# A change to a kernel

A Trainium2 kernel in Tile. Each change is traced through the code before it is run; then its result is given, and at the end why.

## The inputs

From the reference program:

~~~python
kernel_name = 'mk_adj_ffn_d2_adj_256_076f19'
~~~

The reference program's inputs, by name, type and shape:

~~~text
x: float32 [2708, 256]
adj: float32 [2708, 2708]
L0_gnn_weight: float32 [256, 256]
L0_gnn_conv_weight1: float32 [256, 1]
L0_gnn_conv_weight2: float32 [256, 1]
L0_gnn_bias: float32 [256]
L0_ffn_ln1_w: float32 [256]
L0_ffn_ln2_w: float32 [256]
L0_ffn_wq: float32 [256, 256]
L0_ffn_wk: float32 [128, 256]
L0_ffn_wv: float32 [128, 256]
L0_ffn_wo: float32 [256, 256]
L0_ffn_router_w: float32 [8, 256]
L0_ffn_w1: float32 [8, 682, 256]
L0_ffn_w2: float32 [8, 256, 682]
L0_ffn_w3: float32 [8, 682, 256]
L1_gnn_W: float32 [256, 256]
L1_gnn_b: float32 [256]
L1_gnn_S: float32 [512]
L1_ffn_router_w: float32 [8, 256]
L1_ffn_w1: float32 [8, 682, 256]
L1_ffn_w2: float32 [8, 256, 682]
L1_ffn_w3: float32 [8, 682, 256]
~~~

## The kernel

This version passes the check below. Parts that the changes do not touch are left out, as marked.

~~~python
from contextlib import ExitStack
import numpy as np
import concourse.bass as bass
import concourse.tile as tile
from concourse import mybir
from concourse._compat import with_exitstack
from concourse.masks import make_causal_mask, make_identity
F32 = mybir.dt.float32
# ... lines 9 to 14 stand in the diff
C = 256
KC = C // P
NT = (N + P - 1) // P
GW = 512
GROUPS = [(c, min(GW, N - c)) for c in range(0, N, GW)]
NH, NKV, HD = 4, 2, 64
NREP = NH // NKV
# ... lines 22 to 51 stand in the diff
    for i, w in enumerate((w_gnn0, w_gnn1)):
        wt = const.tile([P, KC, C], F32, name=f"wg{i}")
        nc.scalar.dma_start(out=wt, in_=w.rearrange("(k p) c -> p k c", p=P))
        wg.append(wt)
    brow = const.tile([P, 2, C], F32, name="brow")
    nc.scalar.dma_start(out=brow.rearrange("p a c -> p (a c)"), in_=bias_rows.to_broadcast([P, 2 * C]))
    rw = []
    for i, w in enumerate((r0, r1)):
        wt = const.tile([P, KC, NE], F32, name=f"rw{i}")
        nc.scalar.dma_start(out=wt, in_=w.rearrange("(k p) e -> p k e", p=P))
        rw.append(wt)
    ident = const.tile([P, P], F32, name="ident")
    make_identity(nc, ident)
    offdiag = const.tile([P, P], F32, name="offdiag")
    nc.vector.tensor_scalar(offdiag, ident, -1.0, 1.0, ALU.mult, ALU.add)
    mhalf = const.tile([P, 1], F32, name="mhalf")
    nc.gpsimd.memset(mhalf, -0.5)
# ... lines 69 to 74 stand in the diff
        rs = small.tile([P, 1], F32, tag="prs", name="prs")
        nc.gpsimd.tensor_tensor(out=rs[:r], in0=v[:r], in1=mhalf[:r], op=ALU.pow)
        return rs
    def layernorm(dst, src, r):
        st = small.tile([P, nc.vector.BN_STATS_DIM], F32, tag="st", name="st")
        nc.vector.bn_stats(out=st[:r], in_=src)
        mv = small.tile([P, nc.vector.BN_AGGR_DIM], F32, tag="mv", name="mv")
        nc.vector.bn_aggr(out=mv[:r], in_=st[:r])
        rs = power_mhalf(mv[:r, 1:2], r, 1.0, 1e-5)
        nc.vector.tensor_scalar(dst, src, mv[:r, 0:1], rs[:r], ALU.subtract, ALU.mult)
    def rmsnorm(dst, src, r):
        sq = rowp.tile([P, C], F32, tag="sq", name="sq")
        ss = small.tile([P, 1], F32, tag="ss", name="ss")
        nc.vector.scalar_tensor_tensor(sq[:r], src, 1.0, src, ALU.mult, ALU.mult, accum_out=ss[:r])
        rs = power_mhalf(ss[:r], r, 1.0 / C, 1e-6)
        nc.vector.tensor_scalar(dst, src, rs[:r], None, ALU.mult)
    def transpose_row(dst, src, r, psum, weight=None):
        pt = psum.tile([P, KC, P], F32, tag="tr", name="pt")
        for k in range(KC):
            nc.tensor.transpose(pt[:, k, :r], src[:r, k * P:(k + 1) * P], ident[:r, :r])
        if weight is None:
            nc.scalar.copy(dst, pt[:, :, :r])
        else:
# ... lines 98 to 104 stand in the diff
            keep = s.enter_context(tc.tile_pool(name=f"gkeep{layer}", bufs=1))
            adjp = s.enter_context(tc.tile_pool(name=f"adjp{layer}", bufs=3))
            h = keep.tile([P, NT, C], F32, name=f"h{layer}")
            dst_row = keep.tile([P, N], F32, name=f"dst_row{layer}")
            src_col = keep.tile([P, NT], F32, name=f"src_col{layer}")
            def load_adj(t):
                a = adjp.tile([P, N], F32, tag="adj", name=f"adj{layer}_{t}")
                nc.sync.dma_start(out=a[:rows(t)], in_=adj[t * P:t * P + rows(t), :])
                return a
            ahead = [load_adj(t) for t in range(2)]
            with tc.tile_pool(name=f"gprep{layer}", bufs=1) as prep, \
                    tc.tile_pool(name=f"gps{layer}", bufs=2, space=PSUM) as ps:
                xnT = prep.tile([P, KC, N], F32, name="xnT")
                hT = prep.tile([P, KC, N], F32, name="hT")
                vb = prep.tile([P, KC, P], F32, name="vb")
                for k in range(KC):
                    nc.vector.tensor_copy(vb[:, k, :], vec[:, v_dst + k:v_dst + k + 1].to_broadcast([P, P]))
                for t in range(NT):
                    r = rows(t)
                    xn = rowp.tile([P, C], F32, tag="xn", name="xn")
                    layernorm(xn[:r], X[:r, t, :], r)
                    transpose_row(xnT[:, :, t * P:t * P + r], xn, r, ps)
                psc = ps.tile([P, NT], F32, tag="psc", name="psc", bufs=1)
                for c0, wd in GROUPS:
                    for co in range(KC):
                        ph = ps.tile([P, GW], F32, tag="ph", name="ph")
                        for k in range(KC):
                            nc.tensor.matmul(ph[:, :wd], w[:, k, co * P:(co + 1) * P], xnT[:, k, c0:c0 + wd],
                                             start=(k == 0), stop=(k == KC - 1))
                        if layer == 0:
                            nc.scalar.copy(hT[:, co, c0:c0 + wd], ph[:, :wd])
                        else:
                            nc.scalar.activation(hT[:, co, c0:c0 + wd], ph[:, :wd], AF.Identity,
                                                 bias=vec[:, V_B1 + co:V_B1 + co + 1])
                    for t in range(c0 // P, (c0 + wd + P - 1) // P):
                        r = rows(t)
                        pn = ps.tile([P, C], F32, tag="pn", name="pn", bufs=1)
                        for k in range(KC):
                            nc.tensor.matmul(pn[:r], xnT[:, k, t * P:t * P + r], w[:, k, :],
                                             start=(k == 0), stop=(k == KC - 1))
                        if layer == 0:
                            nc.vector.tensor_copy(h[:r, t, :], pn[:r])
                        else:
                            nc.vector.tensor_tensor(h[:r, t, :], pn[:r], brow[:r, 1, :], ALU.add)
                        for k in range(KC):
                            nc.tensor.matmul(psc[:r, t:t + 1], hT[:, k, t * P:t * P + r],
                                             vec[:, v_src + k:v_src + k + 1],
                                             start=(k == 0), stop=(k == KC - 1))
                    pb = ps.tile([P, GW], F32, tag="pb", name="pb", bufs=1)
                    for k in range(KC):
                        nc.tensor.matmul(pb[:, :wd], vb[:, k, :], hT[:, k, c0:c0 + wd],
                                         start=(k == 0), stop=(k == KC - 1))
                    nc.vector.tensor_copy(dst_row[:, c0:c0 + wd], pb[:, :wd])
                nc.vector.tensor_copy(src_col[:, :NT - 1], psc[:, :NT - 1])
                r = rows(NT - 1)
                nc.vector.tensor_copy(src_col[:r, NT - 1:], psc[:r, NT - 1:])
            with tc.tile_pool(name=f"gwork{layer}", bufs=3) as work, \
                    tc.tile_pool(name=f"gpt{layer}", bufs=4) as ptp, \
                    tc.tile_pool(name=f"gps2{layer}", bufs=3, space=PSUM) as ps, \
                    tc.tile_pool(name=f"gpo{layer}", bufs=2, space=PSUM) as pso:
                def softmax_row(t, a):
                    r = rows(t)
                    u = work.tile([P, N], F32, tag="u", name=f"u{layer}_{t}")
                    nc.scalar.activation(u[:r], dst_row[:r], AF.Identity, bias=src_col[:r, t:t + 1])
                    slope = 0.2 if layer == 0 else 0.01
                    nc.vector.scalar_tensor_tensor(u[:r], u[:r], slope, u[:r], ALU.mult, ALU.max)
                    if layer == 1:
                        nc.vector.tensor_scalar(a[:r], a[:r], 0.0, NEG, ALU.is_equal, ALU.mult)
                        nc.vector.tensor_tensor(a[:r, t * P:t * P + r], a[:r, t * P:t * P + r],
                                                offdiag[:r, :r], ALU.mult)
                    nc.vector.tensor_tensor(u[:r], u[:r], a[:r], ALU.add)
                    nm = small.tile([P, 1], F32, tag="nm", name="nm")
                    nc.vector.tensor_reduce(nm[:r], u[:r], AX.X, ALU.max, negate=True)
                    sm = small.tile([P, 1], F32, tag="sm", name="sm")
                    nc.scalar.activation(u[:r], u[:r], AF.Exp, bias=nm[:r], accum_out=sm[:r])
                    ri = small.tile([P, 1], F32, tag="ri", name="ri")
                    nc.vector.reciprocal(ri[:r], sm[:r])
                    if layer == 1:
                        nc.vector.tensor_scalar(ri[:r], ri[:r], -1.0, None, ALU.mult)
                    return u, ri
                def aggregate(t, u):
                    r = rows(t)
                    po = pso.tile([P, C], F32, tag="po", name="po")
                    def product(j0, pT):
                        for j in range(j0, min(j0 + 4, NT)):
                            nc.tensor.matmul(po[:r], pT[:rows(j), j - j0, :r], h[:rows(j), j, :],
                                             start=(j == 0), stop=(j == NT - 1))
                    last = None
                    for b, j0 in enumerate(range(0, NT, 4)):
                        js = range(j0, min(j0 + 4, NT))
                        pt = ps.tile([P, 4, P], F32, tag="pt", name="pt")
                        pT = ptp.tile([P, 4, P], F32, tag="pT", name="pT")
                        for j in js:
                            nc.tensor.transpose(pt[:rows(j), j - j0, :r], u[:r, j * P:j * P + rows(j)],
                                                ident[:r, :r])
                        full = sum(rows(j) == P for j in js)
                        if b % 2:
                            nc.vector.tensor_copy(pT[:, :full, :r], pt[:, :full, :r])
                        else:
                            nc.scalar.copy(pT[:, :full, :r], pt[:, :full, :r])
                        if full < len(js):
                            q = rows(NT - 1)
                            nc.vector.tensor_copy(pT[:q, full, :r], pt[:q, full, :r])
                        if last is not None:
                            product(*last)
                        last = (j0, pT)
                    product(*last)
                    return po
                def finish(t, po, ri):
                    r = rows(t)
                    xt = X[:r, t, :]
                    if layer == 0:
                        nc.vector.scalar_tensor_tensor(xt, po[:r], ri[:r], xt, ALU.mult, ALU.add)
                        nc.gpsimd.tensor_tensor(out=xt, in0=xt, in1=brow[:r, 0, :], op=ALU.add)
                    else:
                        z = rowp.tile([P, C], F32, tag="z", name="z")
                        nc.vector.tensor_scalar(z[:r], po[:r], ri[:r], 88.0, ALU.mult, ALU.min)
                        nc.scalar.activation(z[:r], z[:r], AF.Exp)
                        nc.vector.tensor_scalar(z[:r], z[:r], 1.0, None, ALU.add)
                        nc.vector.reciprocal(z[:r], z[:r])
                        nc.gpsimd.tensor_tensor(out=xt, in0=xt, in1=z[:r], op=ALU.add)
                nxt = softmax_row(0, ahead[0])
                for t in range(NT):
                    cur = nxt
                    if t + 2 < NT:
                        ahead.append(load_adj(t + 2))
                    if t + 1 < NT:
# ... lines 232 to 238 stand in the diff
            kT = ap.tile([HA, NKV, N], F32, name="kT")
            V = ap.tile([P, NT, NKV, HA], F32, name="V")
            wo_sb = ap.tile([HA, NH, C], F32, name="wo_sb")
            nc.vector.memset(wo_sb[0:1], 0.0)
            nc.scalar.dma_start(out=wo_sb[1:HA], in_=wo.rearrange("(h d) c -> d h c", d=HD))
            ones = ap.tile([1, HA], F32, name="ones")
            nc.vector.memset(ones, 1.0)
            cmask = ap.tile([P, P], F32, name="cmask")
            make_causal_mask(nc, cmask, mask_val=NEG)
            cmaskT = ap.tile([P, P], F32, name="cmaskT")
            nc.gpsimd.memset(cmaskT, 0.0)
            nc.gpsimd.affine_select(out=cmaskT, in_=cmaskT, compare_op=ALU.is_ge, fill=NEG, base=0,
                                    pattern=[[1, P]], channel_multiplier=-1)
            nc.vector.memset(qT[:, NT - 1, :, :], 0.0)
            nc.vector.memset(V[:, :, :, 0:1], 1.0)
            with tc.tile_pool(name="af", bufs=2) as af, \
                    tc.tile_pool(name="afp", bufs=1, space=PSUM) as afp, \
                    tc.tile_pool(name="afs", bufs=3, space=PSUM) as afs:
                tb = af.tile([P, NT, 2 * HD], F32, name="tb", bufs=1)
                nc.scalar.dma_start(out=tb, in_=tab.rearrange("p (t d) -> p t d", t=NT))
                wq_sb = af.tile([P, KC, 2 * C], F32, name="wq_sb", bufs=1)
                nc.scalar.dma_start(out=wq_sb, in_=wqkv.rearrange("(k p) d -> p k d", p=P))
                def front(t):
                    r = rows(t)
                    layernorm(XB[:r, t, :], X[:r, t, :], r)
                    hn = rowp.tile([P, C], F32, tag="xn", name="hn")
                    rmsnorm(hn[:r], XB[:r, t, :], r)
                    hT = af.tile([P, KC, P], F32, tag="hT", name="hTt")
                    transpose_row(hT[:, :, :r], hn, r, afp, V_LN1)
                    pq = afp.tile([P, 2 * C], F32, tag="qkv", name="pq")
                    for k in range(KC):
                        nc.tensor.matmul(pq[:r], hT[:, k, :r], wq_sb[:, k, :],
                                         start=(k == 0), stop=(k == KC - 1))
                    nqk = NH + NKV
                    z = pq[:r, :nqk * HD].rearrange("p (h d) -> p h d", d=HD)
                    half = HD // 2
                    def over(a, b):
                        return tb[:r, t, a:b].unsqueeze(1).to_broadcast([r, nqk, b - a])
                    ra = af.tile([P, nqk, HD], F32, tag="ra", name="ra")
                    rb = af.tile([P, nqk, HD], F32, tag="rb", name="rb")
                    nc.vector.tensor_tensor(ra[:r], z, over(0, HD), ALU.mult)
                    nc.vector.tensor_tensor(rb[:r, :, :half], z[:, :, half:], over(HD, HD + half), ALU.mult)
                    nc.vector.tensor_tensor(rb[:r, :, half:], z[:, :, :half], over(HD + half, 2 * HD), ALU.mult)
                    nc.scalar.copy(V[:r, t, :, 1:], pq[:r, nqk * HD:].rearrange("p (h d) -> p h d", d=HD))
                    qk = af.tile([P, nqk, HA], F32, tag="qk", name="qk")
                    nc.gpsimd.memset(qk[:, :NH, 0:1], 0.0)
                    nc.gpsimd.memset(qk[:, NH:, 0:1], 1.0)
                    nc.gpsimd.tensor_tensor(out=qk[:r, :, 1:], in0=ra[:r], in1=rb[:r], op=ALU.add)
                    pqT = afp.tile([HA, NH, P], F32, tag="pqT", name="pqT")
                    for i in range(NH):
                        nc.tensor.transpose(pqT[:, i, :r], qk[:r, i, :], ident[:r, :r])
                    nc.scalar.copy(qT[:, t, :, :r], pqT[:, :, :r])
                    pkT = afp.tile([HA, NKV, P], F32, tag="pkT", name="pkT")
                    for i in range(NKV):
                        nc.tensor.transpose(pkT[:, i, :r], qk[:r, NH + i, :], ident[:r, :r])
                    nc.scalar.copy(kT[:, :, t * P:t * P + r], pkT[:, :, :r])
                def row_max(t):
                    r = rows(t)
                    end = t * P + r
                    chunks = [(c, min(GW, end - c)) for c in range(0, end, GW)]
                    mx = small.tile([P, NH, len(GROUPS)], F32, tag="mx", name="mx")
                    for i in range(NH):
                        for n, (c0, wd) in enumerate(chunks):
# ... lines 302 to 304 left out
                            if c0 + wd == end:
                                d = sc[:r, wd - r:wd]
                                nc.vector.tensor_tensor(d, d, cmask[:r, :r], ALU.add)
                            nc.vector.tensor_reduce(mx[:r, i, n:n + 1], sc[:r, :wd], AX.X, ALU.max)
                    nm = small.tile([P, NH], F32, tag="nmh", name="nmh")
                    nc.vector.tensor_reduce(nm[:r], mx[:r, :, :len(chunks)], AX.X, ALU.max, negate=True)
                    pm = afp.tile([1, NH, P], F32, tag="pm", name="pm")
                    for i in range(NH):
                        nc.tensor.transpose(pm[:, i, :r], nm[:r, i:i + 1], ident[:r, :r])
                    nc.vector.tensor_copy(qT[0:1, t, :, :r], pm[:, :, :r])
                for t in range(NT):
                    front(t)
                    if t:
                        row_max(t - 1)
                row_max(NT - 1)
            with tc.tile_pool(name="ab", bufs=2) as ab, \
                    tc.tile_pool(name="abe", bufs=4) as abe, \
                    tc.tile_pool(name="abs", bufs=3, space=PSUM) as abs_, \
                    tc.tile_pool(name="abo", bufs=2, space=PSUM) as abo, \
                    tc.tile_pool(name="abm", bufs=1, space=PSUM) as abm:
                W2 = NREP * P
                for t0 in range(0, NT, 2):
                    yT = ab.tile([HA, NKV, 2, NREP, P], F32, tag="yT", name="yT")
                    for g in range(NKV):
                        o = abo.tile([HA, 2 * W2], F32, tag="o", name="o")
                        nb = t0 + 2
                        def value(sb, e):
                            nc.tensor.matmul(o, V[:rows(sb), sb, g, :], e[:rows(sb)],
                                             start=(sb == 0), stop=(sb == nb - 1))
                        last = None
                        for sb in range(nb):
                            r = rows(sb)
                            c0 = W2 if sb == t0 + 1 else 0
                            heads = qT[:, t0 + (sb == t0 + 1):t0 + 2, g * NREP:(g + 1) * NREP, :]
                            st = abs_.tile([P, 2 * W2], F32, tag="st", name="stt")
                            nc.tensor.matmul(st[:r, c0:], kT[:, g, sb * P:sb * P + r], heads,
                                             start=True, stop=True)
                            if sb >= t0:
                                d = st[:r, c0:c0 + W2].rearrange("p (h c) -> p h c", h=NREP)
                                nc.vector.tensor_tensor(
                                    d, d, cmaskT[:r].unsqueeze(1).to_broadcast([r, NREP, P]), ALU.add)
                            e = abe.tile([P, 2 * W2], F32, tag="e", name="e")
                            if c0:
                                nc.gpsimd.memset(e[:r, :c0], 0.0)
                            nc.scalar.activation(e[:r, c0:], st[:r, c0:], AF.Exp, scale=1.0 / HD ** 0.5)
                            if last is not None:
                                value(*last)
                            last = (sb, e)
                        value(*last)
                        osb = ab.tile([HA, 2 * W2], F32, tag="osb", name="osb")
                        nc.scalar.copy(osb, o)
                        ri = ab.tile([1, 2 * W2], F32, tag="rio", name="rio")
                        nc.vector.reciprocal(ri, osb[0:1])
                        bc = abm.tile([HA, 2 * W2], F32, tag="bc", name="bc")
                        nc.tensor.matmul(bc, ones, ri, start=True, stop=True)
                        nc.vector.tensor_tensor(yT[:, g].rearrange("d j h c -> d (j h c)"), osb, bc, ALU.mult)
                    for j in range(2):
                        t = t0 + j
                        r = rows(t)
                        pw = abm.tile([P, C], F32, tag="pw", name="pw", bufs=2)
                        for i in range(NH):
                            nc.tensor.matmul(pw[:r], yT[:, i // NREP, j, i % NREP, :r], wo_sb[:, i, :],
# ... lines 367 to 396 stand in the diff
        nc.vector.reciprocal(sm, sm)
        tt(p, p, over(sm), ALU.mult)
        def best(q):
            top = narrow()
            red(top, q, AX.X, ALU.max)
            at = wide()
            tt(at, q, over(top), ALU.is_equal)
            tt(at, at, revb, ALU.mult)
            first = narrow()
            red(first, at, AX.X, ALU.max)
            hot = wide()
            tt(hot, revb, over(first), ALU.is_equal)
            return top, hot
        p1, hot1 = best(p)
        rest = wide()
        nc.vector.scalar_tensor_tensor(rest, hot1, -2.0, p, ALU.mult, ALU.add)
        p2, hot2 = best(rest)
        den = narrow()
# ... lines 415 to 502 stand in the diff
    c, s = np.cos(f), np.sin(f)
    tab = np.concatenate([c, c, -s, s], axis=1).astype(np.float32)
    return np.ascontiguousarray(tab.reshape(NT, P, 2 * HD).transpose(1, 0, 2).reshape(P, -1))
def kernel(**inputs):
    import concourse.bacc as bacc
    from concourse.bass_utils import run_bass_kernel_spmd
    a = {k: np.asarray(v) for k, v in inputs.items()}
    def col(v):
        return v.reshape(KC, P).T
    S = a["L1_gnn_S"]
    arrays = {
        "x": a["x"],
        "adj": a["adj"],
        "vecs": np.concatenate([
            col(a["L0_gnn_conv_weight1"]), col(a["L0_gnn_conv_weight2"]), col(S[:C]), col(S[C:]),
            col(a["L1_gnn_b"]), col(a["L0_ffn_ln1_w"]), col(a["L0_ffn_ln2_w"])], axis=1),
        "bias_rows": np.concatenate([a["L0_gnn_bias"], a["L1_gnn_b"]])[None, :],
        "tab": _rope_table(),
        "w_gnn0": a["L0_gnn_weight"],
        "w_gnn1": a["L1_gnn_W"].T,
        "wqkv": np.concatenate([a["L0_ffn_wq"], a["L0_ffn_wk"], a["L0_ffn_wv"]], axis=0).T,
# ... lines 524 to 527 left out
    for i in range(2):
        for n in ("w1", "w3"):
# ... lines 530 to 533 left out
    args = {k[3:]: nc.dram_tensor(k, v.shape, mybir.dt.from_np(v.dtype), kind="ExternalInput").ap()
            for k, v in arrays.items()}
    out = nc.dram_tensor("out", (N, C), F32, kind="ExternalOutput").ap()
# ... lines 537 to 540 left out
~~~

## The check

Each version is built for the chip and then run in the instruction-level simulator with its race detector on. The run must end, and the outputs must be finite and agree with the reference within bounds. A version can fail by a data race, a semaphore race, a deadlock, NaN or inf, wrong values, a read of memory that it has not written, or a refusal by the build. The simulator fills memory that was never written with NaN and refuses most reads of bytes that still belong to an earlier tile. Tile gives a tile its slot at its first write; tiles of one tag take their slots in the order in which the code first writes them, while other ready work may be reordered; a deadlock over slots is found when the kernel is built.

## Change 1, to the kernel above

~~~diff
--- before.py
+++ after.py
@@ -9,6 +9,8 @@
 AF = mybir.ActivationFunctionType
 ALU = mybir.AluOpType
 AX = mybir.AxisListType
+I32 = mybir.dt.int32
+PE, SP = mybir.EngineType.PE, mybir.EngineType.SP
 PSUM = bass.MemoryType.PSUM
 P = 128
 N = 2708
@@ -22,30 +24,26 @@
 HA = HD + 1
 NE = 8
 HID = 682
-HP = 114
-NHC = (HID + HP - 1) // HP
+NHC = (HID + P - 1) // P
+HH = HID // 2
+CAP = NT * P
+ROW = 268
+NS = (2 * N + NE * (P - 1)) // P
 NEG = -1e30
 V_C1, V_C2, V_SS, V_SD, V_B1, V_LN1, V_LN2 = range(0, 14, 2)
 def rows(t):
     return min(P, N - t * P)
 def hid_rows(k):
-    return min(HP, HID - k * HP)
+    return min(P, HID - k * P)
 @with_exitstack
 def adj_ffn_kernel(ctx, tc, x, adj, vecs, bias_rows, tab, w_gnn0, w_gnn1, wqkv, wo,
                    r0, r1, w1_0, w3_0, w2_0, w1_1, w3_1, w2_1, out):
     nc = tc.nc
     const = ctx.enter_context(tc.tile_pool(name="const", bufs=1))
     resid = ctx.enter_context(tc.tile_pool(name="resid", bufs=1))
-    wpool = ctx.enter_context(tc.tile_pool(name="wpool", bufs=2))
     small = ctx.enter_context(tc.tile_pool(name="small", bufs=4))
     rowp = ctx.enter_context(tc.tile_pool(name="rowp", bufs=3))
-    X = resid.tile([P, NT, C], F32, name="X")
-    for a in range(0, NT - 1, 7):
-        nc.sync.dma_start(
-            out=X[:, a:a + 7, :],
-            in_=x[a * P:(a + 7) * P, :].rearrange("(t p) c -> p t c", p=P),
-        )
-    nc.sync.dma_start(out=X[:rows(NT - 1), NT - 1, :], in_=x[(NT - 1) * P:, :])
+    XR = resid.tile([P, NT, ROW], F32, name="XR")
     vec = const.tile([P, 14], F32, name="vec")
     nc.scalar.dma_start(out=vec, in_=vecs)
     wg = []
@@ -69,6 +67,24 @@
     rev = const.tile([P, NE], F32, name="rev")
     nc.gpsimd.iota(rev, pattern=[[-1, NE]], base=NE, channel_multiplier=0,
                    allow_small_or_imprecise_dtypes=True)
+    def ramp(name, shape, pattern, base=0, mult=0):
+        t = const.tile(shape, F32, name=name)
+        nc.gpsimd.iota(t, pattern=pattern, base=base, channel_multiplier=mult,
+                       allow_small_or_imprecise_dtypes=True)
+        return t
+    pidx = ramp("pidx", [P, 1], [[0, 1]], 0, 1)
+    part = ramp("part", [P, NE], [[CAP, NE]])
+    eidx = ramp("eidx", [P, NE], [[1, NE]])
+    steps = ramp("steps", [P, NT], [[P, NT]])
+    sidx = ramp("sidx", [P, NS], [[1, NS]])
+    upto = ramp("upto", [P, NE, NE], [[1, NE], [-1, NE]])
+    nc.vector.tensor_scalar(upto, upto, 0.0, None, ALU.is_ge)
+    tail = const.tile([P, 1], F32, name="tail")
+    nc.vector.tensor_scalar(tail, pidx, float(rows(NT - 1)), None, ALU.is_lt)
+    allones = const.tile([P, P], F32, name="allones")
+    nc.gpsimd.memset(allones, 1.0)
+    before = ramp("before", [P, P], [[1, P]], 0, -1)
+    nc.vector.tensor_scalar(before, before, 0.0, None, ALU.is_gt)
     def power_mhalf(src, r, mul, eps):
         v = small.tile([P, 1], F32, tag="pv", name="pv")
         nc.vector.tensor_scalar(v[:r], src, mul, eps, ALU.mult, ALU.add)
@@ -98,7 +114,17 @@
             for k in range(KC):
                 nc.scalar.activation(dst[:, k, :], pt[:, k, :r], AF.Copy,
                                      scale=vec[:, weight + k:weight + k + 1])
-    def gnn(layer):
+    def whole(a, b):
+        for t in range(0, NT - 1, 7):
+            yield a[:, t:t + 7, :], b[t * P:(t + 7) * P, :].rearrange("(t p) c -> p t c", p=P)
+        yield a[:rows(NT - 1), NT - 1, :], b[(NT - 1) * P:N, :]
+    def load_x(pool, src, layer):
+        X = pool.tile([P, NT, C], F32, name=f"X{layer}")
+        nc.gpsimd.memset(X[:, NT - 1, :], 0.0)
+        for a, b in whole(X, src):
+            nc.sync.dma_start(out=a, in_=b)
+        return X
+    def gnn(X, layer):
         v_src, v_dst = ((V_C1, V_C2), (V_SS, V_SD))[layer]
         w = wg[layer]
         with ExitStack() as s:
@@ -232,7 +258,7 @@
                         nxt = softmax_row(t + 1, ahead[t + 1])
                     po = aggregate(t, cur[0])
                     finish(t, po, cur[1])
-    def attention(XB):
+    def attention(X, XB):
         with ExitStack() as s:
             ap = s.enter_context(tc.tile_pool(name="attn", bufs=1))
             qT = ap.tile([HA, NT, NH, P], F32, name="qT")
@@ -367,30 +393,19 @@
                                              start=(i == 0), stop=(i == NH - 1))
                         nc.vector.tensor_tensor(XB[:r, t, :], pw[:r], XB[:r, t, :], ALU.add)
                         nc.gpsimd.tensor_tensor(out=X[:r, t, :], in0=X[:r, t, :], in1=XB[:r, t, :], op=ALU.add)
-    def load_expert(w1, w3, w2, e):
-        a = wpool.tile([P, KC, HID], F32, tag="w1", name="w1s")
-        nc.sync.dma_start(out=a, in_=w1[:, e, :].rearrange("(k p) h -> p k h", p=P))
-        b = wpool.tile([P, KC, HID], F32, tag="w3", name="w3s")
-        nc.sync.dma_start(out=b, in_=w3[:, e, :].rearrange("(k p) h -> p k h", p=P))
-        c = wpool.tile([HP, NHC, C], F32, tag="w2", name="w2s")
-        cut = (NHC - 1) * HP
-        nc.sync.dma_start(out=c[:, :NHC - 1, :], in_=w2[e, :cut, :].rearrange("(k p) c -> p k c", p=HP))
-        nc.sync.dma_start(out=c[:HID - cut, NHC - 1, :], in_=w2[e, cut:, :])
-        return a, b, c
-    def gates(pool, G, lg, r, t0, nt):
+    def gates(pool, lg):
         def wide():
-            return pool.tile([P, nt, NE], F32, tag=f"wide{nt}", name="gw", bufs=8)[:r]
+            return pool.tile([P, NT, NE], F32, tag="wide", name="gw", bufs=10)
         def narrow():
-            return pool.tile([P, nt], F32, tag=f"narrow{nt}", name="gn", bufs=8)[:r]
+            return pool.tile([P, NT], F32, tag="narrow", name="gn", bufs=8)
         def over(a):
-            return a.unsqueeze(2).to_broadcast([r, nt, NE])
+            return a.unsqueeze(2).to_broadcast([P, NT, NE])
         tt, red = nc.vector.tensor_tensor, nc.vector.tensor_reduce
-        revb = rev[:r].unsqueeze(1).to_broadcast([r, nt, NE])
-        l = lg[:r, t0:t0 + nt, :]
+        revb = rev.unsqueeze(1).to_broadcast([P, NT, NE])
         m = narrow()
-        red(m, l, AX.X, ALU.max)
+        red(m, lg, AX.X, ALU.max)
         p = wide()
-        tt(p, l, over(m), ALU.subtract)
+        tt(p, lg, over(m), ALU.subtract)
         nc.scalar.activation(p, p, AF.Exp)
         sm = narrow()
         red(sm, p, AX.X, ALU.add)
@@ -415,88 +430,223 @@
         tt(den, p1, p2, ALU.add)
         nc.vector.tensor_scalar(den, den, 1e-9, None, ALU.add)
         nc.vector.reciprocal(den, den)
-        tt(hot1, hot1, hot2, ALU.add)
-        tt(hot1, hot1, p, ALU.mult)
-        tt(G[:r, t0:t0 + nt, :], hot1, over(den), ALU.mult)
-    def experts(layer, XB, weights, first):
+        g = wide()
+        tt(g, hot1, hot2, ALU.add)
+        tt(g, g, p, ALU.mult)
+        tt(g, g, over(den), ALU.mult)
+        for hot in (hot1, hot2):
+            nc.vector.tensor_scalar(hot[:, NT - 1, :], hot[:, NT - 1, :], tail, None, ALU.mult)
+        return g, hot1, hot2
+    def places(pool, ps, xr, hot1, hot2):
+        tt, red = nc.vector.tensor_tensor, nc.vector.tensor_reduce
+        hot = pool.tile([P, NT, NE], F32, name="hot")
+        tt(hot, hot1, hot2, ALU.add)
+        flat = hot.rearrange("p t e -> p (t e)")
+        pr = ps.tile([P, NT, NE], F32, tag="pr", name="pr", bufs=1)
+        nc.tensor.matmul(pr.rearrange("p t e -> p (t e)"), before, flat, start=True, stop=True)
+        pc = ps.tile([P, NT, NE], F32, tag="pc", name="pc", bufs=1)
+        nc.tensor.matmul(pc.rearrange("p t e -> p (t e)"), allones, flat, start=True, stop=True)
+        run = pool.tile([P, NT, NE], F32, tag="run", name="run", bufs=2)
+        nc.vector.tensor_copy(run, pc)
+        step = 1
+        while step < NT:
+            nxt = pool.tile([P, NT, NE], F32, tag="run", name="run", bufs=2)
+            nc.vector.tensor_copy(nxt[:, :step], run[:, :step])
+            tt(nxt[:, step:], run[:, step:], run[:, :NT - step], ALU.add)
+            run = nxt
+            step *= 2
+        rank = pool.tile([P, NT, NE], F32, name="rank")
+        tt(rank, pr, part.unsqueeze(1).to_broadcast([P, NT, NE]), ALU.add)
+        tt(rank[:, 1:], rank[:, 1:], run[:, :NT - 1], ALU.add)
+        pos = []
+        for i, h in enumerate((hot1, hot2)):
+            tt(h, h, rank, ALU.mult)
+            pf = pool.tile([P, NT], F32, name=f"pf{i}")
+            red(pf, h, AX.X, ALU.add)
+            pi = pool.tile([P, NT], I32, name=f"pi{i}")
+            nc.vector.tensor_copy(pi, pf)
+            pos.append(pi)
+        return pos, run[:, NT - 1, :]
+    def slots(keep, pool, cnt):
+        tt, red = nc.vector.tensor_tensor, nc.vector.tensor_reduce
+        def tile3(a, b, name):
+            return pool.tile([P, a, b], F32, tag=name, name=name)
+        full = tile3(NE, NT, "full")
+        tt(full, cnt.unsqueeze(2).to_broadcast([P, NE, NT]),
+           steps.unsqueeze(1).to_broadcast([P, NE, NT]), ALU.is_gt)
+        nb = pool.tile([P, NE], F32, name="nb")
+        red(nb, full, AX.X, ALU.add)
+        lower = tile3(NE, NE, "lower")
+        tt(lower, nb.unsqueeze(1).to_broadcast([P, NE, NE]), upto, ALU.mult)
+        incl = pool.tile([P, NE], F32, name="incl")
+        red(incl, lower, AX.X, ALU.add)
+        past = tile3(NS, NE, "past")
+        tt(past, incl.unsqueeze(1).to_broadcast([P, NS, NE]),
+           sidx.unsqueeze(2).to_broadcast([P, NS, NE]), ALU.is_le)
+        ex = pool.tile([P, NS], F32, name="ex")
+        red(ex, past, AX.X, ALU.add)
+        tt(past, past, nb.unsqueeze(1).to_broadcast([P, NS, NE]), ALU.mult)
+        j = pool.tile([P, NS], F32, name="jrow")
+        red(j, past, AX.X, ALU.add)
+        tt(j, sidx, j, ALU.subtract)
+        nc.vector.tensor_scalar(j, j, float(P), None, ALU.mult)
+        own = keep.tile([P, NS, NE], F32, name="own")
+        tt(own, ex.unsqueeze(2).to_broadcast([P, NS, NE]),
+           eidx.unsqueeze(1).to_broadcast([P, NS, NE]), ALU.is_equal)
+        used = tile3(NS, NE, "used")
+        tt(used, own, cnt.unsqueeze(1).to_broadcast([P, NS, NE]), ALU.mult)
+        left = pool.tile([P, NS], F32, name="left")
+        red(left, used, AX.X, ALU.add)
+        tt(left, left, j, ALU.subtract)
+        live = keep.tile([P, NS], I32, name="live")
+        nc.vector.tensor_scalar(live, left, pidx, None, ALU.is_gt)
+        nc.vector.tensor_scalar(ex, ex, float(NE - 1), None, ALU.min)
+        row = pool.tile([P, NS], F32, name="rowf")
+        nc.vector.scalar_tensor_tensor(row, ex, float(CAP), j, ALU.mult, ALU.add)
+        nc.vector.tensor_scalar(row, row, float(NE * CAP - P), None, ALU.min)
+        tab = keep.tile([P, 2, NS], I32, name="stab")
+        nc.vector.tensor_copy(tab[:, 0, :], ex)
+        nc.vector.tensor_copy(tab[:, 1, :], row)
+        return tab, own, live
+    def experts(layer, XB, w1, w3, w2, xs, acc):
         with ExitStack() as s:
-            fp = s.enter_context(tc.tile_pool(name=f"ffn{layer}", bufs=1))
-            flatT = fp.tile([P, KC, N], F32, name=f"flatT{layer}")
-            G = fp.tile([P, NT, NE], F32, name=f"G{layer}")
-            lg = fp.tile([P, NT, NE], F32, name=f"lg{layer}")
-            hp = s.enter_context(tc.tile_pool(name=f"hh{layer}", bufs=2))
-            sp = s.enter_context(tc.tile_pool(name=f"sil{layer}", bufs=3))
-            with tc.tile_pool(name=f"fps{layer}", bufs=3, space=PSUM) as ps:
+            keep = s.enter_context(tc.tile_pool(name=f"ekeep{layer}", bufs=1))
+            w1s = keep.tile([P, NE, KC, HID], F32, name="w1s")
+            w3s = keep.tile([P, NE, KC, HID], F32, name="w3s")
+            w2s = keep.tile([P, NE, NHC, C], F32, name="w2s")
+            cut = (NHC - 1) * P
+            for e in range(NE):
+                nc.sync.dma_start(out=w1s[:, e], in_=w1[:, e, :].rearrange("(k p) h -> p k h", p=P))
+                nc.sync.dma_start(out=w3s[:, e], in_=w3[:, e, :].rearrange("(k p) h -> p k h", p=P))
+                nc.sync.dma_start(out=w2s[:, e, :NHC - 1, :],
+                                  in_=w2[e, :cut, :].rearrange("(k p) c -> p k c", p=P))
+                nc.sync.dma_start(out=w2s[:HID - cut, e, NHC - 1, :], in_=w2[e, cut:, :])
+            tab, own, live = None, None, None
+            idx = keep.tile([P, NS], I32, name="idx")
+            nc.gpsimd.iota(idx, pattern=[[0, NS]], base=N, channel_multiplier=1)
+            with tc.tile_pool(name=f"route{layer}", bufs=1) as rp, \
+                    tc.tile_pool(name=f"fps{layer}", bufs=2, space=PSUM) as ps:
+                xr = XR
+                nc.gpsimd.iota(xr[:, :, C:C + 1].bitcast(I32), pattern=[[P, NT], [0, 1]], base=0,
+                               channel_multiplier=1)
                 pg = ps.tile([P, NT, NE], F32, tag="pg", name="pg", bufs=1)
                 for t in range(NT):
+                    if layer == 0:
+                        rmsnorm(xr[:, t, :C], XB[:, t, :], P)
+                    xT = rowp.tile([P, KC, P], F32, tag="xT", name="xT")
+                    transpose_row(xT, xr[:, t, :], P, ps, V_LN2 if layer == 0 else None)
+                    for k in range(KC):
+                        nc.tensor.matmul(pg[:, t, :], xT[:, k, :], rw[layer][:, k, :],
+                                         start=(k == 0), stop=(k == KC - 1))
+                lg = rp.tile([P, NT, NE], F32, name="lg")
+                nc.vector.tensor_copy(lg, pg)
+                g, hot1, hot2 = gates(rp, lg)
+                nc.vector.tensor_copy(xr[:, :, C + 1:C + 1 + NE], g)
+                pos, cnt = places(rp, ps, xr, hot1, hot2)
+                for t in range(NT):
                     r = rows(t)
-                    xn = rowp.tile([P, C], F32, tag="xn", name="xn")
-                    if layer == 0:
-                        rmsnorm(xn[:r], XB[:r, t, :], r)
-                    else:
-                        layernorm(xn[:r], X[:r, t, :], r)
-                    transpose_row(flatT[:, :, t * P:t * P + r], xn, r, ps, V_LN2 if layer == 0 else None)
-                    for k in range(KC):
-                        nc.tensor.matmul(pg[:r, t, :], flatT[:, k, t * P:t * P + r], rw[layer][:, k, :],
-                                         start=(k == 0), stop=(k == KC - 1))
-                r = rows(NT - 1)
-                nc.vector.tensor_copy(lg[:, :NT - 1, :], pg[:, :NT - 1, :])
-                nc.vector.tensor_copy(lg[:r, NT - 1, :], pg[:r, NT - 1, :])
-            with tc.tile_pool(name=f"gate{layer}", bufs=1) as gp:
-                gates(gp, G, lg, P, 0, NT - 1)
-                gates(gp, G, lg, rows(NT - 1), NT - 1, 1)
-            with tc.tile_pool(name=f"fpu{layer}", bufs=2, space=PSUM) as pu, \
-                    tc.tile_pool(name=f"fpy{layer}", bufs=3, space=PSUM) as py:
-                def up(e, w, c0, wd):
-                    hh = hp.tile([HP, NHC, GW], F32, tag="hh", name="hh")
-                    for k in range(NHC):
-                        q = hid_rows(k)
-                        pp = []
-                        for wi in w[:2]:
-                            p = pu.tile([P, GW], F32, tag=f"p{len(pp)}", name="pup")
-                            for c in range(KC):
-                                nc.tensor.matmul(p[:q, :wd], wi[:, c, k * HP:k * HP + q],
-                                                 flatT[:, c, c0:c0 + wd],
-                                                 start=(c == 0), stop=(c == KC - 1))
-                            pp.append(p)
-                        sl = sp.tile([HP, GW], F32, tag="sl", name="sl")
-                        nc.scalar.activation(sl[:q, :wd], pp[0][:q, :wd], AF.Silu)
-                        nc.vector.tensor_tensor(hh[:q, k, :wd], sl[:q, :wd], pp[1][:q, :wd], ALU.mult)
-                    return hh
-                def down(e, w, c0, wd, hh):
-                    for t in range(c0 // P, (c0 + wd + P - 1) // P):
-                        r = rows(t)
-                        y = py.tile([P, C], F32, tag="y", name="y")
-                        a = t * P - c0
-                        for k in range(NHC):
-                            q = hid_rows(k)
-                            nc.tensor.matmul(y[:r], hh[:q, k, a:a + r], w[2][:q, k, :],
-                                             start=(k == 0), stop=(k == NHC - 1))
-                        xt = X[:r, t, :]
-                        nc.vector.scalar_tensor_tensor(xt, y[:r], G[:r, t, e:e + 1], xt, ALU.mult, ALU.add)
-                        if layer == 1 and e == NE - 1:
-                            nc.sync.dma_start(out=out[t * P:t * P + r, :], in_=xt)
-                last, nxt = None, first
-                for e in range(NE):
-                    w = nxt
-                    for n, (c0, wd) in enumerate(GROUPS):
-                        hh = up(e, w, c0, wd)
-                        if last is not None:
-                            down(*last)
-                        last = (e, w, c0, wd, hh)
-                        if n == 1 and e + 1 < NE:
-                            nxt = load_expert(*weights, e + 1)
-                down(*last)
-    wts0, wts1 = (w1_0, w3_0, w2_0), (w1_1, w3_1, w2_1)
-    gnn(0)
-    with tc.tile_pool(name="xb", bufs=1) as xbp:
-        XB = xbp.tile([P, NT, C], F32, name="XB")
-        first = load_expert(*wts0, 0)
-        attention(XB)
-        experts(0, XB, wts0, first)
-    gnn(1)
-    first = load_expert(*wts1, 0)
-    experts(1, None, wts1, first)
+                    for p in pos:
+                        nc.gpsimd.indirect_dma_start(
+                            out=xs[:, :], out_offset=bass.IndirectOffsetOnAxis(ap=p[:r, t:t + 1], axis=0),
+                            in_=xr[:r, t, :], in_offset=None)
+                tab, own, live = slots(keep, rp, cnt)
+            with tc.tile_pool(name=f"slot{layer}", bufs=2) as sp, \
+                    tc.tile_pool(name=f"fpu{layer}", bufs=2, space=PSUM) as pu, \
+                    tc.tile_pool(name=f"fpt{layer}", bufs=1, space=PSUM) as pt_:
+                def fetch(k):
+                    row = nc.values_load(tab[0:1, 1, k:k + 1], engines=[SP], min_val=0,
+                                         max_val=NE * CAP - P,
+                                         skip_runtime_bounds_check_because="the table is clamped")
+                    xt = sp.tile([P, ROW], F32, tag="xt", name="xt", bufs=3)
+                    nc.sync.dma_start(out=xt, in_=xs[bass.ds(row, P), :])
+                    return xt
+                def front(k, xt):
+                    gk = sp.tile([P, 1], F32, tag="gk", name="gk", bufs=4)
+                    gj = sp.tile([P, NE], F32, tag="gj", name="gj")
+                    nc.vector.scalar_tensor_tensor(gj, own[:, k, :], 1.0, xt[:, C + 1:C + 1 + NE],
+                                                   ALU.mult, ALU.mult, accum_out=gk)
+                    nc.vector.copy_predicated(idx[:, k:k + 1], live[:, k:k + 1], xt[:, C:C + 1].bitcast(I32))
+                    xT = sp.tile([P, KC, P], F32, tag="xT", name="xTs")
+                    transpose_row(xT, xt, P, pt_, V_LN2 if layer == 0 else None)
+                    return xT, gk
+                def up(h, w, xT, hid):
+                    a, b = h * HH, (h + 1) * HH
+                    pp = []
+                    for i, wi in enumerate((w1s, w3s)):
+                        p = pu.tile([P, HH], F32, tag=f"p{i}", name="pup")
+                        for c in range(KC):
+                            nc.tensor.matmul(p, xT[:, c, :], wi[:, bass.ds(w, 1), c, a:b],
+                                             start=(c == 0), stop=(c == KC - 1))
+                        pp.append(p)
+                    sl = sp.tile([P, HH], F32, tag="sl", name="sl")
+                    nc.scalar.activation(sl, pp[0], AF.Silu)
+                    nc.vector.tensor_tensor(hid[:, a:b], sl, pp[1], ALU.mult)
+                def turn(hid):
+                    hT = sp.tile([P, NHC, P], F32, tag="hT", name="hT")
+                    for g in range(2):
+                        pt = pt_.tile([P, 3, P], F32, tag="ph", name="ph", bufs=2)
+                        for i in range(3):
+                            n = 3 * g + i
+                            nc.tensor.transpose(pt[:hid_rows(n), i, :], hid[:, n * P:n * P + hid_rows(n)], ident)
+                        copy = nc.scalar.copy if g else nc.vector.tensor_copy
+                        if g:
+                            nc.scalar.copy(hT[:, 3:5, :], pt[:, 0:2, :])
+                            nc.scalar.copy(hT[:HID - cut, 5, :], pt[:HID - cut, 2, :])
+                        else:
+                            nc.vector.tensor_copy(hT[:, 0:3, :], pt)
+                    return hT
+                def down(k, w, hT, gk):
+                    y = pt_.tile([P, C], F32, tag="y", name="y")
+                    for n in range(NHC):
+                        q = hid_rows(n)
+                        nc.tensor.matmul(y, hT[:q, n, :], w2s[:q, bass.ds(w, 1), n, :],
+                                         start=(n == 0), stop=(n == NHC - 1))
+                    ys = sp.tile([P, C], F32, tag="ys", name="ys", bufs=3)
+                    nc.vector.tensor_scalar(ys, y, gk, None, ALU.mult)
+                    nc.gpsimd.indirect_dma_start(
+                        out=acc[:, :], out_offset=bass.IndirectOffsetOnAxis(ap=idx[:, k:k + 1], axis=0),
+                        in_=ys, in_offset=None, compute_op=ALU.add)
+                xt = [fetch(k) for k in range(2)]
+                nxt = front(0, xt[0])
+                last = None
+                for k in range(NS):
+                    if k + 2 < NS:
+                        xt.append(fetch(k + 2))
+                    w = nc.values_load(tab[0:1, 0, k:k + 1], engines=[PE], min_val=0, max_val=NE - 1,
+                                       skip_runtime_bounds_check_because="the table is clamped")
+                    xT, gk = nxt
+                    hid = sp.tile([P, HID], F32, tag="hid", name="hid")
+                    up(0, w, xT, hid)
+                    hT = turn(last[2]) if last is not None else None
+                    up(1, w, xT, hid)
+                    if k + 1 < NS:
+                        nxt = front(k + 1, xt[k + 1])
+                    if last is not None:
+                        down(last[0], last[1], hT, last[3])
+                    last = (k, w, hid, gk)
+                hT = turn(last[2])
+                down(last[0], last[1], hT, last[3])
+    dram = ctx.enter_context(tc.tile_pool(name="dram", bufs=1, space=bass.MemoryType.DRAM))
+    xs = [dram.tile([NE * CAP, ROW], F32, name=f"xs{i}") for i in range(2)]
+    acc = [dram.tile([N + P, C], F32, name=f"acc{i}") for i in range(2)]
+    with tc.tile_pool(name="x0", bufs=1) as xp:
+        X = load_x(xp, x, 0)
+        gnn(X, 0)
+        nc.gpsimd.memset(XR[:, NT - 1, :], 0.0)
+        attention(X, XR[:, :, :C])
+        for a, b in whole(X, acc[0]):
+            nc.sync.dma_start(out=b, in_=a)
+    experts(0, XR[:, :, :C], w1_0, w3_0, w2_0, xs[0], acc[0])
+    with tc.tile_pool(name="x1", bufs=1) as xp:
+        X = load_x(xp, acc[0], 1)
+        gnn(X, 1)
+        for a, b in whole(X, acc[1]):
+            nc.sync.dma_start(out=b, in_=a)
+        for t in range(NT):
+            layernorm(XR[:, t, :C], X[:, t, :], P)
+    experts(1, None, w1_1, w3_1, w2_1, xs[1], acc[1])
+    nc.sync.dma_start(out=out.rearrange("n c -> (n c)").rearrange("(p f) -> p f", p=P),
+                      in_=acc[1][:N, :].rearrange("n c -> (n c)").rearrange("(p f) -> p f", p=P))
 def _rope_table():
     inv = 1.0 / 10000.0 ** (np.arange(0, HD, 2, dtype=np.float32) / HD)
     f = np.outer(np.arange(NT * P, dtype=np.float32), inv).astype(np.float32)
~~~

### Trace

1. The hunks in order.
- Adds `I32`, `PE`, `SP`.
- Constants: `NT` = 22, `rows(21)` = 20, `NHC` = 6, `HH` = 341, `CAP` = 2816, `ROW` = 268, `NS` = (5416 + 1016)//128 = 50. `wpool` and resident `X` go; `XR` [128, 22, 268] comes.
- New const tiles `pidx`, `part`, `eidx`, `steps`, `sidx`, `upto`, `tail`, `allones`, `before`.
- `whole`, `load_x`; `gnn` takes `X`.
- `attention` takes `X`.
- `load_expert` goes; `gates` works on all 128 rows, tag "wide" with 10 bufs.
- `gates` returns `g, hot1, hot2`; new `places`, `slots`; `experts` keeps all weights resident, scatters rows to DRAM `xs`, fetches slots, scatter-adds into DRAM `acc`; new top-level order.

2. Does SBUF hold the expert phase? Bytes per partition.
- `ekeep`: `w1s` and `w3s` 8·2·682·4 = 43648 each, `w2s` 8·6·256·4 = 49152, `own` 1600, `idx`, `live`, `stab` 800: about 138850.
- `XR`: 22·268·4 = 23584.
- `const`: about 9 KiB. `rowp`: tags sq, xn, z, xT at 3 × 1024 each = 12288. `small`: a few KiB at most.
- `route`: wide 7040, `past` and `used` 3200, the rest about 7 KiB.
- `slot`: xt 3216, xT 2048, hid 5456, sl 2728, hT 6144, ys 3072, gk and gj small: about 23 KiB.

The total with `slot` is about 208000 bytes; with `route` about 203000. The Trainium skill (SBUF — State Buffer) gives about 208 KiB usable. In bytes with `slot`: 138850 + 23584 + const 9300 + 12288 + small about 1300 + 22900 = 208222, some 4700 under. It fits, narrowly.

3. PSUM banks. `fps`: "tr" 2, `pg` 1 (704 bytes), `pr` 1, `pc` 1 = 5. Slot phase: `p0`, `p1` at 2 bufs (341·4 = 1364 bytes, one bank each) = 4, plus "tr" 1, "ph" 2 (1536 bytes), `y` 1 = 8. Exactly the eight banks. The matmul widths are 8, 176, 341 and 256 columns, all at most 512.

4. Tag rotation in `gates`. Wide allocations: `p`, `at`, `hot1`, `rest`, `at`, `hot2`, `g` = 7, under 10. Narrow: `m`, `sm`, two per `best`, `den` = 7, under 8. "run": steps 1, 2, 4, 8, 16 alternate two slots, each but the last read only by the next. In the slot loop `xt[k+2]` is fetched while `xt[k+1]` waits and `xt[k]` was consumed in trip k−1, so 3 bufs suffice. `hid` of k−1 is consumed by `turn` in trip k, with 2 bufs. `gk` lives from trip k−1 to k+1, with 4 bufs. No slot cycle.

5. Are the padding rows of tile 21 written? `load_x` memsets `X[:, 21, :]` and `XR[:, NT - 1, :]` is memset before `attention`. So `rmsnorm(xr[:, 21, :C], ..., P)` reads zeros in rows 20..127, giving 0·(1e-6)^-0.5 = 0. The layer-1 `layernorm` over `P` rows is likewise 0. `tail` zeroes the hot bits of those rows, so they are neither counted nor scattered (`p[:r, t:t + 1]`).

6. What does the scatter read? `in_=xr[:r, t, :]` takes all 268 columns. Columns 0..255 are the normed row, 256 comes from the iota, 257..264 from `tensor_copy(xr[:, :, C + 1:C + 1 + NE], g)`. Columns 265..267 have no writer for t = 0..20; the memset covers only t = 21. The first scatter therefore reads SBUF bytes never written and carries NaN into `xs`. Downstream, `front` reads only columns 0..264 of `xt`, so this NaN goes no further than the copy.

7. Scatter indices. `rank` = `pr` (same-expert tokens in earlier partitions of the tile) + `part` (e·2816) + the inclusive sum of earlier tiles. Each (token, expert) pair gets e·2816 + its rank, unique and below (e+1)·2816 since a count is at most 2708. Only rows e·2816 .. e·2816 + cnt[e] − 1 of `xs` are ever written; no line clears `xs`.

8. Slot table. The counts sum to 5416, and 5416 = 42·128 + 40, so at least one expert has a partial last block. Take cnt = 677 for each: `nb` = 6, `incl` = 6, 12, .., 48. Slot 5 has ex = 0, j = 640, row 640, `left` = 37. Slots 48 and 49 have ex = 8, clamped to 7, `own` all zero, j = 0 and 128, rows 19712 and 19840, which are written rows.

9. `fetch(5)` runs `dma_start(out=xt, in_=xs[bass.ds(row, P), :])` over rows 640..767. Rows 677..767 of `xs[0]` were never written, so for partitions 37..127 of `xt` the fetch reads unwritten memory in every column. This happens for any routing in which some count is not a multiple of 128, which step 8 shows is always the case.

10. Where would NaN from those rows go, if the fetch let it through? `front(5)` would compute `gj` and `gk` from `xt[:, C + 1:C + 1 + NE]`: NaN on the dead partitions. `transpose_row(xT, xt, P, ...)` passes the NaN tile through the array with `ident`; whether the simulator's transpose moves data or multiplies it, the Trainium skill does not say. If it moves data, NaN stays in columns 37..127 of `xT`, so in partitions 37..127 of `p`, `hid`, `y`, `ys`. `copy_predicated` leaves `idx` at N + p where `live` is 0, so those rows land in `acc` rows 2745..2835, outside `acc[1][:N, :]` and outside `whole`'s `b[(NT - 1) * P:N, :]`. If it multiplies, 0·NaN spoils live tokens and the output. In both cases, if the fetch let it through, compute instructions would consume unwritten data and produce NaN.

11. The scatter-add. `compute_op=ALU.add` reads its destination. `whole(X, acc[0])` writes rows 0..2707 only, so the dump rows 2708..2835 are read unwritten as well. Indices within one DMA are unique: live tokens differ and dump rows are N + p. The Trainium skill (DMA: Bandwidth & Descriptors) says two accumulating DMAs on the same bytes lose writes unless the later waits on the earlier's semaphore. Each names `acc[:, :]`, a pool tile, so Tile tracks them as successive writes; the scatters to `xs[:, :]` and the fetches are tracked the same way.

12. Operand legality. Indirect and accumulating DMAs are issued from GpSimd, as required. `tt(rank, pr, part...)` and `tensor_tensor(hid, sl, pp[1])` each have one PSUM input. The register-offset operands `wi[:, bass.ds(w, 1), c, a:b]` are moving operands with `w` loaded on PE; `row` is loaded on SP, which issues the fetch. Fifty `values_load` calls per engine and layer use registers; their limit is not printed.

13. Forecast. Space and banks close, and no unordered access was found. The certain fault is use of memory with no writer: columns 265..267 of `XR` at the first scatter (step 6), then unwritten rows of `xs` (step 9) and the dump rows of `acc` (step 11). The scatter read comes first, before any NaN reaches arithmetic in step 10. A build refusal over registers or the 4.7 KB margin is possible but not shown. The version is expected to fail on the read of unwritten memory; NaN on the way is the next likeliest report.

Verdict before the run: it reads memory that it has not written, or goes out of bounds (chance of passing: 22 in 100).

### Result

The version read memory that it had not written, or went out of bounds.

~~~text
RuntimeError: Attempt to read data for sbuf tensor XR_67 (id: 6) accessed memory that's partially uninitialized
~~~

## Trying a fix

Step 6 found this fault: `XR_67` is `XR`, partially uninitialized because columns 265..267 lack a writer for t = 0..20. Steps 9 and 11 name the same slip in `xs` and in the dump rows of `acc`. One zeroed `XR`, copied there beforehand, supplies all three.

~~~diff
--- before.py
+++ after.py
@@ -633,5 +633,9 @@
         X = load_x(xp, x, 0)
         gnn(X, 0)
-        nc.gpsimd.memset(XR[:, NT - 1, :], 0.0)
+        nc.gpsimd.memset(XR, 0.0)
+        for i in range(2):
+            for e in range(NE):
+                nc.sync.dma_start(out=xs[i][e * CAP:(e + 1) * CAP, :].rearrange("(t p) c -> p t c", p=P), in_=XR)
+            nc.sync.dma_start(out=acc[i][N:, :], in_=XR[:, 0, :C])
         attention(X, XR[:, :, :C])
         for a, b in whole(X, acc[0]):
~~~

The three pad columns keep their zeros, since later writers touch only columns 0..264. Eight copies of 2816 rows fill each `xs`, and rows 2708..2835 of each `acc` become zero, so dead slots compute zeros. No SBUF is added; the 18 DMAs must finish before `attention` overwrites `XR`, which Tile orders. The remaining risk is a fault hidden behind the first scatter, in the dynamic fetches, register offsets or accumulating scatters. A pass is more likely than not. Chance of passing: 69 in 100.

The patched version passed the check.

The run confirms that the zero fills cure the fault for the check; it was not run on a chip. It does not show that the `xs` and `acc` fills were needed. "dead slots compute zeros" is too wide: with step 8's counts, slots 48 and 49 fetch written rows, and the zero `own` zeroes their output.

## Why change 1 failed

The deciding rule comes from the message: a DMA's read of SBUF bytes that were never written is refused, even where no line uses the values. The message names the tensor, not the instruction; the first scatter, t = 0 of layer 0, is the likely reader. Before the change, the printed lines had neither this padded row nor a full-width read of it. On a chip this read does no harm by the code, because no line uses a column past 264.

On a chip. Only the checker objects to the read of these three columns; by the code no harm to the result on a chip follows from it (not run).

The trace in hindsight. Step 6 decided it. One clause of it did not hold: the scatter carried no NaN into `xs`, because the simulator refused the read.

The version built, which settles the doubts about the margin of step 2 and the registers of step 12. The run stopped at the read, so steps 9 and 10 were not run; step 10 left the transpose's behaviour open.

The patched version writes the `xs` rows and the dump rows of `acc` beforehand. Whether the check would refuse the `xs` rows without those writes stays open. Step 11's ordering of the scatters rested on Tile's tracking; the race detector raised nothing in the patched version.

To carry over. When a change packs several fields into a padded row and moves the whole row by DMA, list the writer of every column for every tile index, padding included, before the first full-width read.
